# Second and fourth layer norms reworked: row sums from the residual adds, centred squares and row scaling on ScalarE, single-buffered statistics

A Trainium2 kernel in raw Bass, reviewed for correctness before it was run.

## The reference

~~~python
import numpy as np
import jax
import jax.numpy as jnp
def _softmax(x, axis=-1):
    return jax.nn.softmax(x, axis=axis)
def _gelu(x):
    return jax.nn.gelu(x, approximate=True)
def _silu(x):
    return jax.nn.silu(x)
def _sigmoid(x):
    return jax.nn.sigmoid(x)
def _layernorm(x, axis=-1, eps=1e-05):
    m = jnp.mean(x, axis=axis, keepdims=True)
    v = jnp.var(x, axis=axis, keepdims=True)
    return (x - m) / jnp.sqrt(v + eps)
def _scatter_add(tgt, idx, src, axis=0):
    return tgt.at[idx].add(src)
def _segment_sum(src, seg, n):
    return jax.ops.segment_sum(src, seg, n)
kernel_name = 'mk_adj_ffn_d2_adj_r2_287ffd'
def setup_inputs(seed: int=0):
    np.random.seed(seed)
    _w = jnp.asarray
    def _rec_inputs():
        import jax
        import jax.numpy as jnp
        _gk = jax.random.key(seed)
        x = -0.0003929 + 0.9999 * jax.random.normal(jax.random.fold_in(_gk, 1), (32, 256, 256), jnp.float32)
        _w = (1.0 + jnp.arange(256, dtype=jnp.float32)) ** (-0.5)
        _w = _w / _w.mean()
        _pij = jnp.clip(0.0078125 * _w[:, None] * _w[None, :], 0.0, 1.0)
        _a = jax.random.uniform(jax.random.fold_in(_gk, 2), (256, 256)) < _pij
        _a = jnp.logical_or(_a, jnp.eye(256, dtype=bool))
        _af = _a.astype(jnp.float32)
        _af = _af * jax.random.uniform(jax.random.fold_in(_gk, 3), (256, 256), jnp.float32, 0.05, 1)
        adj = _af
        return (x, adj)
    x, adj = _rec_inputs()
    def _L0_gnn_setup():
        import jax, jax.numpy as jnp
        import numpy as np
        B, N, D, O = (8, 2048, 256, 256)
        key = jax.random.key(seed)
        k1, k2, k3, k4 = jax.random.split(key, 4)
        x = jax.random.normal(k1, (B, N, D), dtype=jnp.float32)
        adj = jax.random.uniform(k2, (N, N), dtype=jnp.float32)
        weight = jax.random.normal(k3, (D, O), dtype=jnp.float32) * 0.02
        bias = jax.random.normal(k4, (O,), dtype=jnp.float32) * 0.02
        return {'x': x, 'adj': adj, 'weight': weight, 'bias': bias}
    _L0_gnn_all = _L0_gnn_setup()
    _L0_gnn_in = {k: v for k, v in _L0_gnn_all.items() if k in ('weight', 'bias')}
    del _L0_gnn_all
    def _L0_ffn_setup():
        import jax, jax.numpy as jnp
        import numpy as np
        FP8_MAX = 448.0
        K, N = (256, 256)
        key = jax.random.key(seed)
        kx, kw = jax.random.split(key)
        x = jax.random.normal(kx, (8, 4096, K), dtype=jnp.float32)
        weight = jax.random.normal(kw, (K, N), dtype=jnp.float32) * 0.02
        return {'x': x, 'weight': weight}
    _L0_ffn_all = _L0_ffn_setup()
    _L0_ffn_in = {k: v for k, v in _L0_ffn_all.items() if k in ('weight',)}
    del _L0_ffn_all
    def _L1_gnn_setup():
        import jax, jax.numpy as jnp
        import numpy as np
        B, N, D = (8, 1024, 256)
        key = jax.random.key(seed)
        k1, k2, k3, k4, k5 = jax.random.split(key, 5)
        neuron_states = jax.random.normal(k1, (B, N, D), dtype=jnp.float32)
        adjacency = jax.random.randint(k2, (N, N), 0, 2).astype(jnp.float32)
        scale = 1.0 / np.sqrt(D)
        Wq = jax.random.normal(k3, (D, D), dtype=jnp.float32) * scale
        Wk = jax.random.normal(k4, (D, D), dtype=jnp.float32) * scale
        Wv = jax.random.normal(k5, (D, D), dtype=jnp.float32) * scale
        return {'neuron_states': neuron_states, 'adjacency': adjacency, 'Wq': Wq, 'Wk': Wk, 'Wv': Wv}
    _L1_gnn_all = _L1_gnn_setup()
    _L1_gnn_in = {k: v for k, v in _L1_gnn_all.items() if k in ('Wq', 'Wk', 'Wv')}
    del _L1_gnn_all
    def _L1_ffn_setup():
        import jax, jax.numpy as jnp
        import numpy as np
        MARK_AX = 0
        OP_MUL = 1
        OPCODE_BASE = 2
        ALU_LO, ALU_HI = (64, 80)
        AX_CARRY_LO, AX_CARRY_HI = (96, 112)
        OUTPUT_LO, OUTPUT_HI = (128, 144)
        NIB_A, NIB_B, RESULT, OP_START = (0, 1, 2, 3)
        GE_DIM = 160
        N_POS = 8
        N_LAYERS = 7
        OPCODE = 27
        def _decode_nibble(x16):
            return jnp.argmax(x16 > 0.5, axis=-1).astype(x16.dtype)
        key = jax.random.key(seed)
        k1, k2, k3 = jax.random.split(key, 3)
        x_bd = jax.random.uniform(k1, (4, 4096, 256), dtype=jnp.float32)
        W = jax.random.normal(k2, (N_LAYERS, GE_DIM, GE_DIM), dtype=jnp.float32) * 0.05
        b = jax.random.normal(k3, (N_LAYERS, GE_DIM), dtype=jnp.float32) * 0.01
        return {'x_bd': x_bd, 'W': W, 'b': b}
    _L1_ffn_all = _L1_ffn_setup()
    _L1_ffn_in = {k: v for k, v in _L1_ffn_all.items() if k in ('W', 'b')}
    del _L1_ffn_all
    return {'x': x, 'adj': adj, 'L0_gnn_weight': _L0_gnn_in['weight'], 'L0_gnn_bias': _L0_gnn_in['bias'], 'L0_ffn_weight': _L0_ffn_in['weight'], 'L1_gnn_Wq': _L1_gnn_in['Wq'], 'L1_gnn_Wk': _L1_gnn_in['Wk'], 'L1_gnn_Wv': _L1_gnn_in['Wv'], 'L1_ffn_W': _L1_ffn_in['W'], 'L1_ffn_b': _L1_ffn_in['b']}
def reference(x, adj, L0_gnn_weight, L0_gnn_bias, L0_ffn_weight, L1_gnn_Wq, L1_gnn_Wk, L1_gnn_Wv, L1_ffn_W, L1_ffn_b):
    import jax
    import jax.numpy as jnp
    def _L0_gnn_ref(x, adj, weight, bias):
        import jax, jax.numpy as jnp
        import numpy as np
        B, N, D, O = (8, 2048, 256, 256)
        y = jnp.einsum('nm,bmd->bnd', adj, x)
        out = jnp.einsum('bnd,do->bno', y, weight) + bias
        return out
    def _L0_ffn_ref(x, weight):
        import jax, jax.numpy as jnp
        import numpy as np
        FP8_MAX = 448.0
        K, N = (256, 256)
        B, S, _ = x.shape
        x2d = x.reshape(-1, K)
        x_amax = jnp.max(jnp.abs(x2d))
        x_scale = FP8_MAX / jnp.maximum(x_amax, 1e-12)
        x_fp8 = jnp.clip(x2d * x_scale, -FP8_MAX, FP8_MAX).astype(jnp.float8_e4m3fn)
        w_amax = jnp.max(jnp.abs(weight))
        w_scale = FP8_MAX / jnp.maximum(w_amax, 1e-12)
        w_fp8 = jnp.clip(weight.T * w_scale, -FP8_MAX, FP8_MAX).astype(jnp.float8_e4m3fn)
        res = jnp.matmul(x_fp8.astype(jnp.float32), w_fp8.astype(jnp.float32).T)
        out = res * (1.0 / x_scale * (1.0 / w_scale))
        return out.reshape(B, S, N).astype(x.dtype)
    def _L1_gnn_ref(neuron_states, adjacency, Wq, Wk, Wv):
        import jax, jax.numpy as jnp
        import numpy as np
        B, N, D = (8, 1024, 256)
        q = jnp.einsum('bnd,ed->bne', neuron_states, Wq)
        k = jnp.einsum('bnd,ed->bne', neuron_states, Wk)
        v = jnp.einsum('bnd,ed->bne', neuron_states, Wv)
        rel = jnp.einsum('bnd,bmd->bnm', q, k)
        rel = adjacency.T[None, :, :] * rel
        rel = rel / jnp.linalg.norm(rel, axis=2, keepdims=True)
        return jnp.einsum('bnm,bmd->bnd', rel, v)
    def _L1_ffn_ref(x_bd, W, b):
        import jax, jax.numpy as jnp
        import numpy as np
        MARK_AX = 0
        OP_MUL = 1
        OPCODE_BASE = 2
        ALU_LO, ALU_HI = (64, 80)
        AX_CARRY_LO, AX_CARRY_HI = (96, 112)
        OUTPUT_LO, OUTPUT_HI = (128, 144)
        NIB_A, NIB_B, RESULT, OP_START = (0, 1, 2, 3)
        GE_DIM = 160
        N_POS = 8
        N_LAYERS = 7
        OPCODE = 27
        def _decode_nibble(x16):
            return jnp.argmax(x16 > 0.5, axis=-1).astype(x16.dtype)
        B, S, D = x_bd.shape
        mask = (x_bd[..., MARK_AX] >= 0.5) & (x_bd[..., OP_MUL] >= 0.5)
        a_lo = _decode_nibble(x_bd[..., ALU_LO:ALU_LO + 16])
        a_hi = _decode_nibble(x_bd[..., ALU_HI:ALU_HI + 16])
        b_lo = _decode_nibble(x_bd[..., AX_CARRY_LO:AX_CARRY_LO + 16])
        b_hi = _decode_nibble(x_bd[..., AX_CARRY_HI:AX_CARRY_HI + 16])
        op_val = x_bd[..., OPCODE_BASE + OPCODE]
        x_ge = jnp.zeros((B, S, N_POS, GE_DIM), dtype=x_bd.dtype)
        x_ge = x_ge.at[..., 0, NIB_A].set(a_lo)
        x_ge = x_ge.at[..., 1, NIB_A].set(a_hi)
        x_ge = x_ge.at[..., 0, NIB_B].set(b_lo)
        x_ge = x_ge.at[..., 1, NIB_B].set(b_hi)
        x_ge = x_ge.at[..., :, OP_START + OPCODE].set(op_val[..., None])
        h = x_ge
        for i in range(N_LAYERS):
            h = jnp.einsum('bspd,ed->bspe', h, W[i]) + b[i]
            if i < N_LAYERS - 1:
                h = jax.nn.relu(h)
        res_lo = jnp.clip(jnp.round(h[..., 0, RESULT]), 0, 15).astype(jnp.int32)
        res_hi = jnp.clip(jnp.round(h[..., 1, RESULT]), 0, 15).astype(jnp.int32)
        m = mask[..., None].astype(x_bd.dtype)
        add_lo = 2.0 * jax.nn.one_hot(res_lo, 16, dtype=x_bd.dtype) * m
        add_hi = 2.0 * jax.nn.one_hot(res_hi, 16, dtype=x_bd.dtype) * m
        out = x_bd.at[..., OUTPUT_LO:OUTPUT_LO + 16].add(add_lo)
        out = out.at[..., OUTPUT_HI:OUTPUT_HI + 16].add(add_hi)
        return out
    x = x + _L0_gnn_ref(_layernorm(x, axis=-1), adj, L0_gnn_weight, L0_gnn_bias)
    x = x + _L0_ffn_ref(_layernorm(x, axis=-1), L0_ffn_weight)
    x = x + _L1_gnn_ref(_layernorm(x, axis=-1), adj, L1_gnn_Wq, L1_gnn_Wk, L1_gnn_Wv)
    x = x + _L1_ffn_ref(_layernorm(x, axis=-1), L1_ffn_W, L1_ffn_b)
    return x
_drawn_inputs = setup_inputs
def setup_inputs(seed=0):
    import zlib
    import numpy as np
    out = dict(_drawn_inputs(seed))
    spreads = {}
    factors = {}
    for name, (base, spread) in spreads.items():
        noise = np.random.default_rng([zlib.crc32(name.encode()), seed]).standard_normal(out[name].shape)
        drawn = base * np.exp(spread * noise) if base else spread * noise
        out[name] = jnp.asarray(drawn.astype(out[name].dtype))
    for name, factor in factors.items():
        out[name] = (out[name] * factor).astype(out[name].dtype)
    return out
~~~

## The kernel before

This version passed the check below.

Parts that the change does not touch are left out, as marked.

~~~python
from contextlib import ExitStack
import concourse.bass as bass
from concourse import mybir
from concourse.alu_op_type import AluOpType as ALU
ACT = mybir.ActivationFunctionType
AX = mybir.AxisListType
F32 = mybir.dt.float32
BF16 = mybir.dt.bfloat16
I32 = mybir.dt.int32
P = 128
EPS = 1e-5
FP8_MAX = 448.0
AMAX_FLOOR = 1e-12
MAGIC_SHIFT = float(1 << 20)
MIN_NORMAL = 2.0 ** -6
EXPONENT_BITS = 0x7F800000
HALF_BIT = 0x00400000
INT_MAGIC = float(1 << 23)
MARK_COL, MUL_COL, OPCODE_COL = 0, 1, 29
NIBBLES_COL, NIBBLES = 64, 4
OUTPUT_COL, OUTPUT_W = 128, 32
NIB = 16
GE_A, GE_B, GE_OP, GE_RESULT = 0, 1, 30, 2
N_POS_USED = 2
# ... lines 25 to 34 left out
def adj_ffn_kernel(nc, x, adj, adj_turned, gnn_w, gnn_b, ffn_w, wq, wk, wv_turned, mlp, layers, ge, out):
    B, N, D = x.shape
    LAYERS, GE = layers, ge
    NT = N // P
    DT = D // P
    TILES = B * NT
    UB = 2
    UT = UB * NT
    UNITS = B // UB
    UW = UT * D
    BW = NT * D
    REM = GE - P
    CHUNKS = P // REM
    CW = 512
    SLOTS = CW * CHUNKS // N_POS_USED // P
    HALF = SLOTS // 2
    BLOCKS = TILES // SLOTS
    HID = LAYERS - 2
    RELUS = LAYERS - 1
    NF = NIBBLES + 1
    x_rows = x.rearrange("b (h p) d -> p (b h) d", p=P)
    out_rows = out.rearrange("b (h p) d -> p (b h) d", p=P)
    with ExitStack() as ctx:
        def sb(name, shape, dt=F32):
            return ctx.enter_context(nc.sbuf_tensor(name, shape, dt))
        def sem(name):
            return ctx.enter_context(nc.semaphore(name))
        x_all = sb("x_all", [P, TILES, D])
        xn_all = sb("xn_all", [P, TILES, D])
        ident = sb("ident", [P, P])
        ident_bf = sb("ident_bf", [P, P], BF16)
        eps = sb("eps", [P, 1])
        ones = sb("ones", [P, TILES])
        adj_nat = sb("adj_nat", [P, NT, N])
        adj_t = sb("adj_t", [P, NT, N])
        gnn_w_sb = sb("gnn_w_sb", [P, DT, D])
        ffn_w_sb = sb("ffn_w_sb", [P, DT, D])
        ffn_wq = sb("ffn_wq", [P, DT, D], BF16)
# ... lines 73 to 88 left out
        iota_up = sb("iota_up", [P, NIB])
        buf_w = sb("buf_w", [P, UW])
        buf_m = sb("buf_m", [P, UW])
        buf_t = sb("buf_t", [P, UW])
        buf_n = sb("buf_n", [P, UW])
        buf_1 = sb("buf_1", [P, UW])
        buf_2 = sb("buf_2", [P, UW])
        buf_3 = sb("buf_3", [P, UW])
        buf_4 = sb("buf_4", [P, UW])
        buf_5 = sb("buf_5", [P, UW])
        q_rows = sb("q_rows", [P, UT, D], BF16)
        q_t = sb("q_t", [P, UB, DT, N], BF16)
        stats = sb("stats", [P, 2, UT, 6])
        mv = sb("mv", [P, 2, UT, 2])
        std = sb("std", [P, 4, UT])
        rstd = sb("rstd", [P, 4, UT])
        amax_u = sb("amax_u", [P, UNITS])
        amax_p = sb("amax_p", [P, 2])
        amax = sb("amax", [P, 2])
        fscale = sb("fscale", [P, 2])
        fscale_up = sb("fscale_up", [P, 1])
        finv = sb("finv", [P, 2])
        fout = sb("fout", [P, 1])
        most = sb("most", [P, 1])
        most_i = sb("most_i", [P, 1], I32)
        found = sb("found", [P, N_POS_USED, SLOTS])
        psum = ctx.enter_context(nc.psum_tensor("psum", [P, 8, 512], F32))
# ... lines 116 to 124 left out
        rel_t = buf_4[:].rearrange("p (b m n) -> p b m n", b=UB, m=NT)
        rel_sq = buf_5[:].rearrange("p (b m n) -> p b m n", b=UB, m=NT)
        hit = wq_sb[:].rearrange("p e d -> p (e d)")[:, 0:UT * NIBBLES * NIB].rearrange("p (t i) -> p t i", t=UT)
        code = wk_sb[:].rearrange("p e d -> p (e d)")[:, 0:TILES * NIBBLES].rearrange("p (t g) -> p t g", g=NIBBLES)
        feats = gnn_w_sb[:].rearrange("p e d -> p (e d)")[:, 0:NF * TILES].rearrange("p (f t) -> p f t", f=NF)
        free = ffn_w_sb[:].rearrange("p e d -> p (e d)")
        mask = free[:, 0:2 * TILES].rearrange("p (a t) -> p a t", a=2)
        pos, slot_of, spread_r = (free[:, i * TILES:(i + 1) * TILES] for i in (2, 3, 4))
        digit = free[:, 5 * TILES:(5 + N_POS_USED) * TILES].rearrange("p (t a) -> p t a", a=N_POS_USED)
        f_rows = buf_w[:].rearrange("p (s f) -> p s f", f=P)
        f_t = buf_m[:].rearrange("p (h c) -> p h c", h=2)
        hid = [buf_1[:, 0:CW], buf_1[:, CW:2 * CW], buf_2[:, 0:CW], buf_2[:, CW:2 * CW]]
        hid_r = [buf_3[:, 0:CW], buf_5[:, 0:CW]]
        last_sb = buf_3[:, CW:2 * CW]
        sel = buf_4[:, 0:SLOTS * TILES].rearrange("p (s t) -> p s t", s=SLOTS)
        prod = buf_4[:, SLOTS * TILES:2 * SLOTS * TILES]
        onehot = xn_all[:, 0:TILES * OUTPUT_W // D, :].rearrange("p a b -> p (a b)")
        def unit(buf, k):
            return buf[:, bass.ds(UT * k, UT), :] if not isinstance(k, int) else buf[:, UT * k:UT * (k + 1), :]
        def half(buf, k, b):
            t = UT * k + NT * b
            return buf[:, bass.ds(t, NT), :] if not isinstance(k, int) else buf[:, t:t + NT, :]
        def column(buf, k):
            return buf[:, bass.ds(k, 1)] if not isinstance(k, int) else buf[:, k:k + 1]
        def after(k, first=0):
            return k >= first if isinstance(k, int) else True
        x_loaded = [sem("x_loaded_even"), sem("x_loaded_odd")]
        adj_loaded, gnn_loaded, ffn_loaded = sem("adj_loaded"), sem("gnn_loaded"), sem("ffn_loaded")
        att_loaded, mlp_loaded = sem("att_loaded"), sem("mlp_loaded")
        consts_ready, zeros_ready = sem("consts_ready"), sem("zeros_ready")
        ident_ready = sem("ident_ready")
        ln_stats = [sem(f"ln{i}_stats") for i in range(4)]
        ln_moments = [sem(f"ln{i}_moments") for i in range(4)]
        ln_std = [sem(f"ln{i}_std") for i in range(4)]
        ln_rstd = [sem(f"ln{i}_rstd") for i in range(4)]
        ln_rows = [sem(f"ln{i}_rows") for i in range(4)]
        y_done, y_moved, gnn_done, bias_added = sem("y_done"), sem("y_moved"), sem("gnn_done"), sem("bias_added")
        x1_added, amax_seen = sem("x1_added"), sem("amax_seen")
        prep_done, prep_moved = sem("prep_done"), sem("prep_moved")
        amax_parts, amax_ready, scale_step, scales_ready = (
            sem("amax_parts"), sem("amax_ready"), sem("scale_step"), sem("scales_ready"))
        wq_step, ffn_wq_ready = sem("wq_step"), sem("ffn_wq_ready")
        scaled_ready, exponent_ready, magic_ready = sem("scaled_ready"), sem("exponent_ready"), sem("magic_ready")
        summed_ready, q_ready = sem("summed_ready"), sem("q_ready")
# ... lines 169 to 191 left out
        Y, G = (1, 2), (3, 4)
        QT, QK, FFN, VB, REL, XT, ATT, SS = 0, (1, 2), (3, 4), (5, 6), (1, 2), (3, 4), (5, 6), 7
        PREP = 7
        MAIN, RB, LAST, FT = (1, 2, 3, 4), 5, 0, (6, 7)
        block = ctx.enter_context(nc.Block())
        @block.sync
        def _(sp):
            for par in range(2):
                sp.dma_start(unit(x_all, par), unit(x_rows, par)).then_inc(x_loaded[par], 16)
            with sp.Fori(1, UNITS // 2) as j:
                for par in range(2):
                    sp.wait_ge(x_loaded[par], 16 * j)
                    stand_alone(sp, "sp")
                    sp.dma_start(unit(x_all, 2 * j + par), unit(x_rows, 2 * j + par)).then_inc(x_loaded[par], 16)
            def store(k):
                sp.wait_ge(base_ready, k + 1)
                stand_alone(sp, "sp")
                if after(k, 1):
                    sp.wait_ge(base_left, 16 * k)
                    sp.wait_ge(base_right, 16 * k)
                stand_alone(sp, "sp")
                sp.dma_start(unit(out_rows, k)[:, :, 0:OUTPUT_COL],
                             unit(x_all, k)[:, :, 0:OUTPUT_COL]).then_inc(base_left, 16)
                sp.dma_start(unit(out_rows, k)[:, :, OUTPUT_COL + OUTPUT_W:D],
                             unit(x_all, k)[:, :, OUTPUT_COL + OUTPUT_W:D]).then_inc(base_right, 16)
            store(0)
            with sp.Fori(1, UNITS) as k:
                store(k)
            sp.wait_ge(final_ready, 1)
            sp.dma_start(out_rows[:, :, OUTPUT_COL:OUTPUT_COL + OUTPUT_W],
                         x_all[:, :, OUTPUT_COL:OUTPUT_COL + OUTPUT_W]).then_inc(output_stored, 16)
            sp.wait_ge(base_left, 16 * UNITS)
            sp.wait_ge(base_right, 16 * UNITS)
            sp.wait_ge(output_stored, 16)
        @block.gpsimd
        def _(pool):
            pool.memset(ident[:], 0.0).then_inc(zeros_ready, 1)
            pool.wait_ge(zeros_ready, 1)
            pool.affine_select(out=ident[:], in_=ident[:], compare_op=ALU.not_equal, fill=1.0, base=0,
                               pattern=[[-1, P]], channel_multiplier=1).then_inc(ident_ready, 1)
            pool.memset(eps[:], EPS)
            pool.memset(ones[:], 1.0).then_inc(consts_ready, 1)
            pool.wait_ge(ident_ready, 1)
# ... lines 235 to 241 left out
            def add_bias(k):
                pool.wait_ge(ln_rows[0], k + 1)
                pool.tensor_tensor(unit(x_all, k), unit(x_all, k),
                                   bias_bc.unsqueeze(1).to_broadcast([P, UT, D]), ALU.add).then_inc(bias_added, 1)
            with pool.Fori(0, UNITS) as k:
                add_bias(k)
            pool.wait_ge(amax_parts, 2)
            pool.partition_all_reduce(amax[:], amax_p[:], P, bass.bass_isa.ReduceOp.max).then_inc(amax_ready, 1)
            with pool.Fori(0, UNITS) as k:
                pool.wait_ge(ln_rows[3], k + 1)
                pool.tensor_tensor(unit(x_all, k), unit(x_all, k), unit(xn_all, k), ALU.add).then_inc(base_ready, 1)
            pool.memset(buf_w[:], 0.0).then_inc(f_zeroed, 1)
            pool.wait_ge(counted, 1)
            pool.partition_all_reduce(most[:], pos[:, TILES - 1:TILES], P, bass.bass_isa.ReduceOp.max).then_inc(most_ready, 1)
        @block.scalar
        def _(act):
            def load(dst, src, s):
                act.dma_start(dst, src).then_inc(s, 16)
            def rows(w):
                return w.rearrange("(t p) d -> p t d", p=P)
            load(adj_t[:], rows(adj_turned), adj_loaded)
            load(gnn_w_sb[:], rows(gnn_w), gnn_loaded)
            load(bias_bc, gnn_b.partition_broadcast(P), gnn_loaded)
            load(ffn_w_sb[:], rows(ffn_w), ffn_loaded)
            load(adj_nat[:], rows(adj), att_loaded)
            for dst, src in ((wq_sb, wq), (wk_sb, wk), (wv_t, wv_turned)):
                load(dst[:], rows(src), att_loaded)
            load(mlp_sb[:], mlp, mlp_loaded)
            def root(n, k, src=None):
                act.wait_ge(ln_moments[n], k + 1)
                act.activation(std[:, n], mv[:, n % 2, :, 1], ACT.Sqrt, bias=eps[:, 0:1]).then_inc(ln_std[n], 1)
            act.wait_ge(consts_ready, 1)
            root(0, 0)
            def phase_a(k, par, last=False):
                if not last:
                    root(0, k + 1)
                for b in range(UB):
                    act.wait_ge(y_done, UB * k + b + 1)
                    act.copy(y_t[par][:, b].rearrange("p e n -> p (e n)"), psum[:, Y[b], :]).then_inc(y_moved, 1)
                if after(k, 1):
                    root(1, k - 1)
            phase_a(0, 0)
            phase_a(1, 1)
            with act.Fori(1, UNITS // 2 - 1) as j:
                for par in range(2):
                    phase_a(2 * j + par, par)
            phase_a(UNITS - 2, 0)
            phase_a(UNITS - 1, 1, last=True)
            root(1, UNITS - 1)
            act.wait_ge(prep_done, 1)
            act.copy(qk_w[:].rearrange("p e d -> p (e d)"), psum[:, PREP, :]).then_inc(prep_moved, 1)
            def scale_up(k):
                if after(k, 1):
                    act.wait_ge(q_ready, k)
                act.activation(buf_w[:], unit(xn_all, k).rearrange("p t d -> p (t d)"), ACT.Copy,
                               scale=fscale_up[:, 0:1]).then_inc(scaled_ready, 1)
            def move_q(k):
                act.wait_ge(q_turned, k + 1)
                act.copy(q_t[:].rearrange("p b e n -> p (b e n)"), psum[:, QT, :].bitcast(BF16)).then_inc(q_t_ready, 1)
            def move_xt(k):
                for b in range(UB):
# ... lines 303 to 315 left out
            def root_norm(k):
                act.wait_ge(ss_done, k + 1)
                act.activation(std[:, 0], psum[:, SS, 0:UT], ACT.Sqrt).then_inc(norm_ready, 1)
            act.wait_ge(scales_ready, 1)
            scale_up(0)
            scale_up(1)
            move_q(0)
            root(2, 0)
            move_xt(0)
            def phase_b(k, final=None):
                nxt = final is None or final < UNITS - 1
                nxt2 = final is None or final < UNITS - 2
                if nxt:
                    move_q(k + 1)
                if after(k, 1):
                    root(3, k - 1)
                move_qk(k)
                if nxt2:
                    scale_up(k + 2)
                move_v(k, 0)
                if nxt:
                    root(2, k + 1)
                move_v(k, 1)
                square_rel(k)
                if nxt:
                    move_xt(k + 1)
                root_norm(k)
            phase_b(0)
            with act.Fori(1, UNITS - 2) as k:
                phase_b(k)
            phase_b(UNITS - 2, UNITS - 2)
            phase_b(UNITS - 1, UNITS - 1)
            root(3, UNITS - 1)
            act.wait_ge(mlp_loaded, 16)
            def relu(dst, src, bias, s):
                act.activation(dst, src, ACT.Relu, bias=bias).then_inc(s, 1)
            def mlp_block(j):
                for h in range(2):
                    act.wait_ge(f_turned, 2 * j + h + 1)
                    act.copy(f_t[:, h, :], psum[:, FT[h], :]).then_inc(f_t_ready, 1)
                for l in range(RELUS):
                    act.wait_ge(rem_done, RELUS * j + l + 1)
                    relu(hid_r[l % 2], psum[:, RB, :], b_rem[:, l:l + 1], hid_r_ready)
                    for c in range(0, CHUNKS, 2):
                        act.wait_ge(main_done[c], RELUS * j + l + 1)
                        relu(hid[c], psum[:, MAIN[c], :], b_main[:, l:l + 1], hid_ready[c])
                act.wait_ge(last_done, j + 1)
                act.activation(last_sb, psum[:, LAST, :], ACT.Identity, bias=b_out[:, 0:1]).then_inc(last_ready, 1)
            mlp_block(0)
            act.wait_ge(most_int, 1)
# ... lines 366 to 370 left out
        def _(pe):
            pe.wait_ge(adj_loaded, 16)
            pe.wait_ge(gnn_loaded, 32)
            def y_part(k, par):
                pe.wait_ge(ln_rows[0], k + 1)
                for b in range(UB):
                    if after(k, 1):
                        pe.wait_ge(y_moved, UB * (k - 1) + b + 1)
                    for e in range(DT):
# ... lines 380 to 384 left out
            def gnn_part(k, par):
                for b in range(UB):
                    pe.wait_ge(y_moved, UB * k + b + 1)
                    if after(k, 1):
                        pe.wait_ge(x1_added, UB * (k - 1) + b + 1)
                    for h in range(NT):
                        for e in range(DT):
                            mm = pe.matmul(psum[:, G[b], h * D:(h + 1) * D],
                                           y_t[par][:, b, e, h * P:(h + 1) * P], gnn_w_sb[:, e, :],
                                           start=e == 0, stop=e == DT - 1)
                    mm.then_inc(gnn_done, 1)
# ... lines 396 to 409 left out
            def turn_q(k):
                pe.wait_ge(q_ready, k + 1)
                if after(k, 1):
                    pe.wait_ge(q_t_ready, k)
                bank = psum[:, QT, :].bitcast(BF16)
# ... lines 415 to 420 left out
            def ffn(k):
                pe.wait_ge(q_t_ready, k + 1)
                for b in range(UB):
                    if after(k, 1):
                        pe.wait_ge(xt_moved, UB * (k - 1) + b + 1)
                    for h in range(NT):
# ... lines 427 to 430 left out
            def turn_x(k):
                pe.wait_ge(ln_rows[2], k + 1)
                for b in range(UB):
                    for e in range(DT):
# ... lines 435 to 438 left out
            def qk(k):
                pe.wait_ge(xt_moved, UB * (k + 1))
                for o in range(DT):
                    if after(k, 1):
                        pe.wait_ge(rel_masked, UB * (k - 1) + o + 1)
                    for e in range(DT):
# ... lines 445 to 447 left out
            def values(k):
                for b in range(UB):
                    if after(k, 1):
                        pe.wait_ge(x3_added, UB * (k - 1) + b + 1)
                    for m in range(NT):
# ... lines 453 to 473 left out
            def sum_squares(k):
                pe.wait_ge(sq_ready, UB * (k + 1))
                if after(k, 1):
                    pe.wait_ge(norm_ready, k)
                for b in range(UB):
# ... lines 479 to 485 left out
            pe.wait_ge(consts_ready, 2)
            pe.wait_ge(x1_added, UB * UNITS)
            pe.wait_ge(ffn_wq_ready, 1)
            turn_q(0)
# ... lines 490 to 551 left out
                mm.then_inc(last_turned, 1)
            mlp_block(0)
            pe.wait_ge(most_int, 1)
            n = pe.value_load(most_i[0:1, 0:1])
            with pe.Fori(1, BLOCKS) as j:
                with pe.If(SLOTS * j < n):
                    mlp_block(j)
        @block.vector
        def _(dve):
            def moments(n, k):
                stand_alone(dve, "dve")
                for i in range(UT):
                    ins = dve.bn_stats(stats[:, n % 2, i], tile_of(x_all, k, i))
                ins.then_inc(ln_stats[n], 1)
                dve.wait_ge(ln_stats[n], k + 1)
                stand_alone(dve, "dve")
                for i in range(UT):
                    ins = dve.bn_aggr(mv[:, n % 2, i], stats[:, n % 2, i])
                ins.then_inc(ln_moments[n], 1)
            def tile_of(buf, k, i):
                return buf[:, UT * k + i, :]
            def normalise(n, k, dst):
                dve.wait_ge(ln_std[n], k + 1)
                dve.reciprocal(rstd[:, n], std[:, n]).then_inc(ln_rstd[n], 1)
                dve.wait_ge(ln_rstd[n], k + 1)
                for i in range(UT):
                    ins = dve.tensor_scalar(dst(i), tile_of(x_all, k, i), mv[:, n % 2, i, 0:1], rstd[:, n, i:i + 1],
                                            ALU.subtract, ALU.mult)
                ins.then_inc(ln_rows[n], 1)
            dve.wait_ge(ffn_loaded, 16)
            dve.tensor_reduce(amax_p[:, 1:2], ffn_w_sb[:].rearrange("p e d -> p (e d)"), AX.X, ALU.max,
                              apply_absolute_value=True).then_inc(amax_parts, 1)
            def first_norm(k, par, j):
                dve.wait_ge(x_loaded[par], 16 * (j + 1))
                moments(0, k)
            def first_rows(k, par):
                if after(k, 2):
                    dve.wait_ge(y_done, UB * (k - 1))
                normalise(0, k, lambda i: xn_a[par][:, i, :])
            def add_gnn(k):
                dve.wait_ge(bias_added, k + 1)
                for b in range(UB):
                    dve.wait_ge(gnn_done, UB * k + b + 1)
                    dve.tensor_tensor(half(x_all, k, b), psum[:, G[b], :].rearrange("p (h d) -> p h d", h=NT),
                                      half(x_all, k, b), ALU.add).then_inc(x1_added, 1)
                dve.wait_ge(x1_added, UB * (k + 1))
            def see_amax(k):
                dve.wait_ge(ln_rows[1], k + 1)
                dve.tensor_reduce(column(amax_u, k), unit(xn_all, k).rearrange("p t d -> p (t d)"), AX.X, ALU.max,
                                  apply_absolute_value=True).then_inc(amax_seen, 1)
            def phase_a(k, par, j, nxt=True):
                if nxt:
                    first_norm(k + 1, 1 - par, j + par)
                if after(k, 2):
                    see_amax(k - 2)
                if nxt:
                    first_rows(k + 1, 1 - par)
                if after(k, 1):
                    add_gnn(k - 1)
                    moments(1, k - 1)
                    normalise(1, k - 1, lambda i: tile_of(xn_all, k - 1, i))
            first_norm(0, 0, 0)
            first_rows(0, 0)
            phase_a(0, 0, 0)
            phase_a(1, 1, 0)
            with dve.Fori(1, UNITS // 2 - 1) as j:
                for par in range(2):
                    phase_a(2 * j + par, par, j)
            phase_a(UNITS - 2, 0, UNITS // 2 - 1)
            phase_a(UNITS - 1, 1, UNITS // 2 - 1, nxt=False)
            phase_a(UNITS, 0, UNITS // 2, nxt=False)
            see_amax(UNITS - 1)
            dve.wait_ge(amax_seen, UNITS)
            dve.tensor_reduce(amax_p[:, 0:1], amax_u[:], AX.X, ALU.max).then_inc(amax_parts, 1)
            dve.wait_ge(amax_ready, 1)
            dve.wait_ge(consts_ready, 3)
            dve.tensor_scalar(amax[:], amax[:], AMAX_FLOOR, None, ALU.max).then_inc(scale_step, 1)
            dve.wait_ge(scale_step, 1)
            dve.reciprocal(finv[:], amax[:]).then_inc(scale_step, 1)
            dve.wait_ge(scale_step, 2)
            dve.tensor_scalar(fscale[:], finv[:], FP8_MAX, None, ALU.mult).then_inc(scale_step, 1)
            dve.wait_ge(scale_step, 3)
            dve.tensor_scalar(fscale_up[:], fscale[:, 0:1], MAGIC_SHIFT, None, ALU.mult).then_inc(scales_ready, 1)
            dve.reciprocal(finv[:], fscale[:]).then_inc(scale_step, 1)
            dve.wait_ge(scale_step, 4)
            dve.tensor_tensor(fout[:], finv[:, 0:1], finv[:, 1:2], ALU.mult).then_inc(scale_step, 1)
            def exponents(m, w):
                return dve.tensor_scalar(m.bitcast(I32), w.bitcast(I32), EXPONENT_BITS, HALF_BIT,
                                         ALU.bitwise_and, ALU.bitwise_or)
            def at_least(m):
                return dve.tensor_scalar(m, m, 1.5 * MIN_NORMAL * MAGIC_SHIFT, None, ALU.max)
            def quantise(k):
                src = unit(xn_all, k).rearrange("p t d -> p (t d)")
                dve.wait_ge(scaled_ready, k + 1)
                exponents(buf_m[:], buf_w[:]).then_inc(exponent_ready, 1)
# ... lines 647 to 649 left out
                dve.scalar_tensor_tensor(out=buf_t[:], in0=src, scalar=fscale[:, 0:1], in1=buf_m[:],
                                         op0=ALU.mult, op1=ALU.add).then_inc(summed_ready, 1)
                dve.wait_ge(summed_ready, k + 1)
                if after(k, 1):
                    dve.wait_ge(q_turned, k)
                dve.tensor_tensor(q_rows[:].rearrange("p t d -> p (t d)"), buf_t[:], buf_m[:],
# ... lines 656 to 658 left out
            wa, wb, wc = (b[:, 0:DT * D] for b in (buf_1, buf_2, buf_3))
            dve.tensor_scalar(wa, w_flat, fscale[:, 1:2], MAGIC_SHIFT, ALU.mult, ALU.mult).then_inc(wq_step, 1)
            dve.wait_ge(wq_step, 1)
            exponents(wb, wa).then_inc(wq_step, 1)
# ... lines 663 to 665 left out
            dve.scalar_tensor_tensor(out=wc, in0=w_flat, scalar=fscale[:, 1:2], in1=wb,
                                     op0=ALU.mult, op1=ALU.add).then_inc(wq_step, 1)
            dve.wait_ge(wq_step, 4)
            dve.tensor_tensor(ffn_wq[:].rearrange("p e d -> p (e d)"), wc, wb, ALU.subtract).then_inc(ffn_wq_ready, 1)
            def add_ffn(k):
                for b in range(UB):
                    dve.wait_ge(ffn_done, UB * k + b + 1)
                    dve.scalar_tensor_tensor(out=half(x_all, k, b), in0=psum[:, FFN[b], :].rearrange("p (h d) -> p h d", h=NT),
                                             scalar=fout[:, 0:1], in1=half(x_all, k, b),
                                             op0=ALU.mult, op1=ALU.add).then_inc(x2_added, 1)
                dve.wait_ge(x2_added, UB * (k + 1))
            def mask_relations(k):
                for b in range(UB):
                    dve.wait_ge(rel_done, UB * k + b + 1)
                    dve.tensor_tensor(rel_t[:, b], psum[:, REL[b], :].rearrange("p (m n) -> p m n", m=NT), adj_nat[:],
                                      ALU.mult).then_inc(rel_masked, 1)
            def add_att(k):
                dve.wait_ge(norm_ready, k + 1)
                dve.reciprocal(rstd[:, 0], std[:, 0]).then_inc(inv_ready, 1)
                dve.wait_ge(inv_ready, k + 1)
                for b in range(UB):
                    dve.wait_ge(att_done, UB * k + b + 1)
                    for h in range(NT):
                        i = b * NT + h
                        ins = dve.scalar_tensor_tensor(
                            out=tile_of(x_all, k, i), in0=psum[:, ATT[b], h * D:(h + 1) * D],
                            scalar=rstd[:, 0, i:i + 1], in1=tile_of(x_all, k, i), op0=ALU.mult, op1=ALU.add)
                    ins.then_inc(x3_added, 1)
                dve.wait_ge(x3_added, UB * (k + 1))
            def nibbles(k):
                dve.wait_ge(ln_rows[3], k + 1)
                dve.scalar_tensor_tensor(
                    out=hit, in0=unit(xn_all, k)[:, :, NIBBLES_COL:NIBBLES_COL + NIBBLES * NIB], scalar=0.5,
                    in1=iota_down[:].unsqueeze(1).to_broadcast([P, UT, NIBBLES * NIB]),
                    op0=ALU.is_gt, op1=ALU.mult).then_inc(hits_ready, 1)
                dve.wait_ge(hits_ready, k + 1)
                dve.tensor_reduce(unit(code, k), hit.rearrange("p t (g i) -> p t g i", g=NIBBLES),
                                  AX.X, ALU.max).then_inc(codes_ready, 1)
            def finish(k):
                add_att(k)
                moments(3, k)
            def fourth_rows(k):
                normalise(3, k, lambda i: tile_of(xn_all, k, i))
            dve.wait_ge(scale_step, 5)
            add_ffn(0)
            moments(2, 0)
            normalise(2, 0, lambda i: xn_b[:, i, :])
            quantise(1)
            def phase_b(k, final=None):
                nxt = final is None or final < UNITS - 1
                nxt2 = final is None or final < UNITS - 2
                if after(k, 1):
                    finish(k - 1)
                if nxt:
                    add_ffn(k + 1)
                    moments(2, k + 1)
                if after(k, 1):
                    fourth_rows(k - 1)
                if nxt:
                    normalise(2, k + 1, lambda i: xn_b[:, i, :])
                if after(k, 1):
                    nibbles(k - 1)
                mask_relations(k)
                if nxt2:
                    quantise(k + 2)
            phase_b(0)
            with dve.Fori(1, UNITS - 2) as k:
                phase_b(k)
            phase_b(UNITS - 2, UNITS - 2)
            phase_b(UNITS - 1, UNITS - 1)
            finish(UNITS - 1)
            fourth_rows(UNITS - 1)
            nibbles(UNITS - 1)
            def xn_col(c):
                return xn_all[:, :, c]
            dve.tensor_scalar(mask[:, 0], xn_col(MUL_COL), 0.5, None, ALU.is_ge).then_inc(mask_step, 1)
            dve.wait_ge(mask_step, 1)
            dve.scalar_tensor_tensor(out=mask[:, 1], in0=xn_col(MARK_COL), scalar=0.5, in1=mask[:, 0],
                                     op0=ALU.is_ge, op1=ALU.mult).then_inc(mask_step, 1)
            dve.wait_ge(mask_step, 2)
            dve.tensor_tensor_scan(pos, ones[:], mask[:, 1], 0.0, ALU.mult, ALU.add).then_inc(counted, 1)
            dve.wait_ge(counted, 1)
            dve.tensor_tensor(slot_of, pos, mask[:, 1], ALU.mult).then_inc(slots_step, 1)
            dve.wait_ge(codes_ready, UNITS)
            by_tile = feats[:, 0:NIBBLES, :].rearrange("p f t -> p t f")
            dve.tensor_scalar(by_tile, code, -1.0, float(NIB), ALU.mult, ALU.add).then_inc(feats_step, 1)
            dve.wait_ge(feats_step, 1)
            dve.scalar_tensor_tensor(out=by_tile, in0=code, scalar=0.0, in1=by_tile,
                                     op0=ALU.is_gt, op1=ALU.mult).then_inc(feats_step, 1)
            dve.tensor_copy(feats[:, NIBBLES, :], xn_col(OPCODE_COL)).then_inc(feats_step, 1)
            dve.memset(digit, 0.0).then_inc(digit_zeroed, 1)
# ... lines 757 to 762 left out
            def mlp_block(j):
                if after(j, 1):
                    dve.wait_ge(f_turned, 2 * j)
                slots = iota_slot[:, bass.ds(SLOTS * j, SLOTS)] if not isinstance(j, int) else iota_slot[:, 0:SLOTS]
                dve.tensor_tensor(sel, slot_of.unsqueeze(1).to_broadcast([P, SLOTS, TILES]),
                                  slots.unsqueeze(2).to_broadcast([P, SLOTS, TILES]), ALU.is_equal).then_inc(selected, 1)
# ... lines 769 to 771 left out
                for f in range(NF):
                    if f:
                        dve.wait_ge(product, steps * j + 2 * f)
                    elif after(j, 1):
                        dve.wait_ge(f_ready, j)
                    dve.tensor_tensor(prod_s, sel, feats[:, f, :].unsqueeze(1).to_broadcast([P, SLOTS, TILES]),
                                      ALU.mult).then_inc(product, 1)
                    dve.wait_ge(product, steps * j + 2 * f + 1)
                    dve.tensor_reduce(f_rows[:, :, f:f + 1], prod_s, AX.X,
                                      ALU.add).then_inc(product if f < NF - 1 else f_ready, 1)
                for l in range(RELUS):
                    for c in range(1, CHUNKS, 2):
                        dve.wait_ge(main_done[c], RELUS * j + l + 1)
                        dve.tensor_scalar(hid[c], psum[:, MAIN[c], :], b_main[:, l:l + 1], 0.0,
                                          ALU.add, ALU.max).then_inc(hid_ready[c], 1)
                dve.wait_ge(last_turned, j + 1)
                got = psum[:, FT[0], :].rearrange("p (s c r) -> p s c r", c=CHUNKS, r=REM)[:, :, :, 0]
                into = found[:].rearrange("p a (h s) -> p s h a", h=2)
                for a in range(N_POS_USED):
                    ins = dve.tensor_scalar(into[:, :, :, a], got[:, :, a:CHUNKS:N_POS_USED], 0.0, float(NIB - 1), ALU.max, ALU.min)
                ins.then_inc(clip_step, 1)
                dve.wait_ge(clip_step, 3 * j + 1)
                dve.tensor_scalar(found[:], found[:], INT_MAGIC, INT_MAGIC, ALU.add, ALU.subtract).then_inc(clip_step, 1)
                dve.wait_ge(clip_step, 3 * j + 2)
                dve.tensor_scalar(found[:], found[:], 1.0, None, ALU.add).then_inc(clip_step, 1)
                dve.wait_ge(clip_step, 3 * j + 3)
                prod_t = prod.rearrange("p (t s) -> p t s", s=SLOTS)
                for a in range(N_POS_USED):
                    if after(j, 1) or a:
                        dve.wait_ge(spread_sum, N_POS_USED * j + a)
                    else:
                        dve.wait_ge(digit_zeroed, 1)
                    dve.tensor_tensor(prod_t, sel.rearrange("p s t -> p t s"),
                                      found[:, a, :].unsqueeze(1).to_broadcast([P, TILES, SLOTS]),
                                      ALU.mult).then_inc(spread_step, 1)
                    dve.wait_ge(spread_step, 2 * (N_POS_USED * j + a) + 1)
                    dve.tensor_reduce(spread_r.unsqueeze(2), prod_t, AX.X, ALU.add).then_inc(spread_step, 1)
                    dve.wait_ge(spread_step, 2 * (N_POS_USED * j + a) + 2)
                    dve.tensor_tensor(digit[:, :, a], digit[:, :, a], spread_r, ALU.add).then_inc(spread_sum, 1)
            mlp_block(0)
            dve.wait_ge(most_int, 1)
# ... lines 813 to 823 left out
            dve.wait_ge(final_step, 1)
            cols = x_all[:, :, OUTPUT_COL:OUTPUT_COL + OUTPUT_W]
            dve.scalar_tensor_tensor(out=cols, in0=onehot.rearrange("p (t c) -> p t c", t=TILES), scalar=2.0, in1=cols,
                                     op0=ALU.mult, op1=ALU.add).then_inc(final_ready, 1)
def lay_out_mlp(w, b):
    import numpy as np
# ... lines 830 to 857 left out
def kernel(x, adj, L0_gnn_weight, L0_gnn_bias, L0_ffn_weight, L1_gnn_Wq, L1_gnn_Wk, L1_gnn_Wv, L1_ffn_W, L1_ffn_b):
# ... lines 859 to 870 left out
    args = [nc.dram_tensor(name, a.shape, mybir.dt.from_np(a.dtype), kind="ExternalInput").ap()
            for name, a in laid.items()]
    out = nc.dram_tensor("out", x.shape, F32, kind="ExternalOutput").ap()
# ... lines 874 to 876 left out
~~~

## The change

The change takes work off VectorE for the second and fourth layer norms. The residual adds now also produce row sums through `accum_out`. ScalarE squares the centred rows with an accumulator to get the variance, then writes the normalised rows as `rstd * x + shift`. `bn_stats` and `bn_aggr` remain only for the first and third norms, so `stats` and `mv` lose their second half, and the VectorE order is rearranged to hide the ScalarE latency.

~~~diff
--- before.py
+++ after.py
@@ -97,10 +97,14 @@
         buf_4 = sb("buf_4", [P, UW])
         buf_5 = sb("buf_5", [P, UW])
         q_rows = sb("q_rows", [P, UT, D], BF16)
         q_t = sb("q_t", [P, UB, DT, N], BF16)
-        stats = sb("stats", [P, 2, UT, 6])
-        mv = sb("mv", [P, 2, UT, 2])
+        stats = sb("stats", [P, UT, 6])
+        mv = sb("mv", [P, UT, 2])
+        sums = sb("sums", [P, UT])
+        squares = sb("squares", [P, UT])
+        nmean = sb("nmean", [P, UT])
+        shift = sb("shift", [P, UT])
         std = sb("std", [P, 4, UT])
         rstd = sb("rstd", [P, 4, UT])
         amax_u = sb("amax_u", [P, UNITS])
         amax_p = sb("amax_p", [P, 2])
@@ -137,8 +141,9 @@
         hid_r = [buf_3[:, 0:CW], buf_5[:, 0:CW]]
         last_sb = buf_3[:, CW:2 * CW]
         sel = buf_4[:, 0:SLOTS * TILES].rearrange("p (s t) -> p s t", s=SLOTS)
         prod = buf_4[:, SLOTS * TILES:2 * SLOTS * TILES]
+        spare = gnn_w_sb[:, 1, :]
         onehot = xn_all[:, 0:TILES * OUTPUT_W // D, :].rearrange("p a b -> p (a b)")
         def unit(buf, k):
             return buf[:, bass.ds(UT * k, UT), :] if not isinstance(k, int) else buf[:, UT * k:UT * (k + 1), :]
         def half(buf, k, b):
@@ -152,8 +157,10 @@
         adj_loaded, gnn_loaded, ffn_loaded = sem("adj_loaded"), sem("gnn_loaded"), sem("ffn_loaded")
         att_loaded, mlp_loaded = sem("att_loaded"), sem("mlp_loaded")
         consts_ready, zeros_ready = sem("consts_ready"), sem("zeros_ready")
         ident_ready = sem("ident_ready")
+        ln_squares = [sem(f"ln{i}_squares") for i in range(4)]
+        ln_shift = [sem(f"ln{i}_shift") for i in range(4)]
         ln_stats = [sem(f"ln{i}_stats") for i in range(4)]
         ln_moments = [sem(f"ln{i}_moments") for i in range(4)]
         ln_std = [sem(f"ln{i}_std") for i in range(4)]
         ln_rstd = [sem(f"ln{i}_rstd") for i in range(4)]
@@ -268,9 +275,23 @@
                 load(dst[:], rows(src), att_loaded)
             load(mlp_sb[:], mlp, mlp_loaded)
             def root(n, k, src=None):
                 act.wait_ge(ln_moments[n], k + 1)
-                act.activation(std[:, n], mv[:, n % 2, :, 1], ACT.Sqrt, bias=eps[:, 0:1]).then_inc(ln_std[n], 1)
+                act.activation(std[:, n], mv[:, :, 1], ACT.Sqrt, bias=eps[:, 0:1]).then_inc(ln_std[n], 1)
+            def spread(n, k):
+                act.wait_ge(ln_moments[n], k + 1)
+                for i in range(UT):
+                    ins = act.activation(buf_5[:, 0:D] if n == 1 else spare, x_all[:, UT * k + i, :], ACT.Square,
+                                         bias=nmean[:, i:i + 1], accum_out=squares[:, i:i + 1])
+                ins.then_inc(ln_squares[n], 1)
+                act.wait_ge(ln_squares[n], k + 1)
+                act.activation(std[:, n], squares[:], ACT.Sqrt, scale=1.0 / D, bias=eps[:, 0:1]).then_inc(ln_std[n], 1)
+            def scale_rows(n, k):
+                act.wait_ge(ln_shift[n], k + 1)
+                for i in range(UT):
+                    ins = act.activation(xn_all[:, UT * k + i, :], x_all[:, UT * k + i, :], ACT.Identity,
+                                         scale=rstd[:, n, i:i + 1], bias=shift[:, i:i + 1])
+                ins.then_inc(ln_rows[n], 1)
             act.wait_ge(consts_ready, 1)
             root(0, 0)
             def phase_a(k, par, last=False):
                 if not last:
@@ -278,17 +299,19 @@
                 for b in range(UB):
                     act.wait_ge(y_done, UB * k + b + 1)
                     act.copy(y_t[par][:, b].rearrange("p e n -> p (e n)"), psum[:, Y[b], :]).then_inc(y_moved, 1)
                 if after(k, 1):
-                    root(1, k - 1)
+                    spread(1, k - 1)
+                    scale_rows(1, k - 1)
             phase_a(0, 0)
             phase_a(1, 1)
             with act.Fori(1, UNITS // 2 - 1) as j:
                 for par in range(2):
                     phase_a(2 * j + par, par)
             phase_a(UNITS - 2, 0)
             phase_a(UNITS - 1, 1, last=True)
-            root(1, UNITS - 1)
+            spread(1, UNITS - 1)
+            scale_rows(1, UNITS - 1)
             act.wait_ge(prep_done, 1)
             act.copy(qk_w[:].rearrange("p e d -> p (e d)"), psum[:, PREP, :]).then_inc(prep_moved, 1)
             def scale_up(k):
                 if after(k, 1):
@@ -327,10 +350,12 @@
                 nxt2 = final is None or final < UNITS - 2
                 if nxt:
                     move_q(k + 1)
                 if after(k, 1):
-                    root(3, k - 1)
+                    spread(3, k - 1)
                 move_qk(k)
+                if after(k, 1):
+                    scale_rows(3, k - 1)
                 if nxt2:
                     scale_up(k + 2)
                 move_v(k, 0)
                 if nxt:
@@ -344,9 +369,10 @@
             with act.Fori(1, UNITS - 2) as k:
                 phase_b(k)
             phase_b(UNITS - 2, UNITS - 2)
             phase_b(UNITS - 1, UNITS - 1)
-            root(3, UNITS - 1)
+            spread(3, UNITS - 1)
+            scale_rows(3, UNITS - 1)
             act.wait_ge(mlp_loaded, 16)
             def relu(dst, src, bias, s):
                 act.activation(dst, src, ACT.Relu, bias=bias).then_inc(s, 1)
             def mlp_block(j):
@@ -560,25 +586,34 @@
         def _(dve):
             def moments(n, k):
                 stand_alone(dve, "dve")
                 for i in range(UT):
-                    ins = dve.bn_stats(stats[:, n % 2, i], tile_of(x_all, k, i))
+                    ins = dve.bn_stats(stats[:, i], tile_of(x_all, k, i))
                 ins.then_inc(ln_stats[n], 1)
                 dve.wait_ge(ln_stats[n], k + 1)
                 stand_alone(dve, "dve")
                 for i in range(UT):
-                    ins = dve.bn_aggr(mv[:, n % 2, i], stats[:, n % 2, i])
+                    ins = dve.bn_aggr(mv[:, i], stats[:, i])
                 ins.then_inc(ln_moments[n], 1)
             def tile_of(buf, k, i):
                 return buf[:, UT * k + i, :]
             def normalise(n, k, dst):
                 dve.wait_ge(ln_std[n], k + 1)
                 dve.reciprocal(rstd[:, n], std[:, n]).then_inc(ln_rstd[n], 1)
                 dve.wait_ge(ln_rstd[n], k + 1)
                 for i in range(UT):
-                    ins = dve.tensor_scalar(dst(i), tile_of(x_all, k, i), mv[:, n % 2, i, 0:1], rstd[:, n, i:i + 1],
+                    ins = dve.tensor_scalar(dst(i), tile_of(x_all, k, i), mv[:, i, 0:1], rstd[:, n, i:i + 1],
                                             ALU.subtract, ALU.mult)
                 ins.then_inc(ln_rows[n], 1)
+            def mean(n, k):
+                dve.tensor_scalar(nmean[:], sums[:], -1.0 / D, None, ALU.mult).then_inc(ln_moments[n], 1)
+            def scale_and_shift(n, k):
+                dve.wait_ge(ln_std[n], k + 1)
+                dve.reciprocal(rstd[:, n], std[:, n]).then_inc(ln_rstd[n], 1)
+                dve.wait_ge(ln_rstd[n], k + 1)
+                if after(k, 1):
+                    dve.wait_ge(ln_rows[n], k)
+                dve.tensor_tensor(shift[:], nmean[:], rstd[:, n], ALU.mult).then_inc(ln_shift[n], 1)
             dve.wait_ge(ffn_loaded, 16)
             dve.tensor_reduce(amax_p[:, 1:2], ffn_w_sb[:].rearrange("p e d -> p (e d)"), AX.X, ALU.max,
                               apply_absolute_value=True).then_inc(amax_parts, 1)
             def first_norm(k, par, j):
@@ -591,26 +626,31 @@
             def add_gnn(k):
                 dve.wait_ge(bias_added, k + 1)
                 for b in range(UB):
                     dve.wait_ge(gnn_done, UB * k + b + 1)
-                    dve.tensor_tensor(half(x_all, k, b), psum[:, G[b], :].rearrange("p (h d) -> p h d", h=NT),
-                                      half(x_all, k, b), ALU.add).then_inc(x1_added, 1)
+                    for h in range(NT):
+                        i = b * NT + h
+                        ins = dve.scalar_tensor_tensor(
+                            out=tile_of(x_all, k, i), in0=psum[:, G[b], h * D:(h + 1) * D], scalar=1.0,
+                            in1=tile_of(x_all, k, i), op0=ALU.mult, op1=ALU.add, accum_out=sums[:, i:i + 1])
+                    ins.then_inc(x1_added, 1)
                 dve.wait_ge(x1_added, UB * (k + 1))
             def see_amax(k):
                 dve.wait_ge(ln_rows[1], k + 1)
                 dve.tensor_reduce(column(amax_u, k), unit(xn_all, k).rearrange("p t d -> p (t d)"), AX.X, ALU.max,
                                   apply_absolute_value=True).then_inc(amax_seen, 1)
             def phase_a(k, par, j, nxt=True):
                 if nxt:
                     first_norm(k + 1, 1 - par, j + par)
+                if nxt:
+                    first_rows(k + 1, 1 - par)
+                if after(k, 1):
+                    add_gnn(k - 1)
+                    mean(1, k - 1)
                 if after(k, 2):
                     see_amax(k - 2)
-                if nxt:
-                    first_rows(k + 1, 1 - par)
-                if after(k, 1):
-                    add_gnn(k - 1)
-                    moments(1, k - 1)
-                    normalise(1, k - 1, lambda i: tile_of(xn_all, k - 1, i))
+                if after(k, 1):
+                    scale_and_shift(1, k - 1)
             first_norm(0, 0, 0)
             first_rows(0, 0)
             phase_a(0, 0, 0)
             phase_a(1, 1, 0)
@@ -688,9 +728,10 @@
                     for h in range(NT):
                         i = b * NT + h
                         ins = dve.scalar_tensor_tensor(
                             out=tile_of(x_all, k, i), in0=psum[:, ATT[b], h * D:(h + 1) * D],
-                            scalar=rstd[:, 0, i:i + 1], in1=tile_of(x_all, k, i), op0=ALU.mult, op1=ALU.add)
+                            scalar=rstd[:, 0, i:i + 1], in1=tile_of(x_all, k, i), op0=ALU.mult, op1=ALU.add,
+                            accum_out=sums[:, i:i + 1])
                     ins.then_inc(x3_added, 1)
                 dve.wait_ge(x3_added, UB * (k + 1))
             def nibbles(k):
                 dve.wait_ge(ln_rows[3], k + 1)
@@ -702,11 +743,9 @@
                 dve.tensor_reduce(unit(code, k), hit.rearrange("p t (g i) -> p t g i", g=NIBBLES),
                                   AX.X, ALU.max).then_inc(codes_ready, 1)
             def finish(k):
                 add_att(k)
-                moments(3, k)
-            def fourth_rows(k):
-                normalise(3, k, lambda i: tile_of(xn_all, k, i))
+                mean(3, k)
             dve.wait_ge(scale_step, 5)
             add_ffn(0)
             moments(2, 0)
             normalise(2, 0, lambda i: xn_b[:, i, :])
@@ -719,9 +758,9 @@
                 if nxt:
                     add_ffn(k + 1)
                     moments(2, k + 1)
                 if after(k, 1):
-                    fourth_rows(k - 1)
+                    scale_and_shift(3, k - 1)
                 if nxt:
                     normalise(2, k + 1, lambda i: xn_b[:, i, :])
                 if after(k, 1):
                     nibbles(k - 1)
@@ -733,9 +772,9 @@
                 phase_b(k)
             phase_b(UNITS - 2, UNITS - 2)
             phase_b(UNITS - 1, UNITS - 1)
             finish(UNITS - 1)
-            fourth_rows(UNITS - 1)
+            scale_and_shift(3, UNITS - 1)
             nibbles(UNITS - 1)
             def xn_col(c):
                 return xn_all[:, :, c]
             dve.tensor_scalar(mask[:, 0], xn_col(MUL_COL), 0.5, None, ALU.is_ge).then_inc(mask_step, 1)
~~~

## The check

The check is the build for the chip, then a run in the instruction-level simulator with its race detector on. The run must end, and the outputs must be finite and agree with the reference within bounds. The ways it can end:

A. it passes
B. a data race: two accesses to the same memory (SBUF, PSUM or DRAM) that nothing orders, a PSUM bank conflict among them
C. a semaphore race: a wait that different increments can meet, or an increment or clear that is not ordered with a wait and can change what the wait sees
D. deadlock or hang: instructions wait on each other for ever, whether the build finds the cycle, the simulator stops, or the run times out
E. NaN or inf turns up in an output or on the way
F. wrong values: finite, but they differ from the reference by more than the check allows
G. a read of memory that was never written or still holds another tile's data, or an access out of bounds
H. the build refuses the kernel: no space, an operand or instruction that the hardware rules do not allow, or a check of the builder such as low-precision accumulation
I. the chip stops the program with an error

## The review, before the run

Sizes: B=32, N=D=256, so UT=4, UB=2, UNITS=16.

**Statistics chain, norms 1 and 3**
- `sums`: VectorE writes it in `add_gnn`/`add_att`. `mean` reads it after `dve.wait_ge(x1_added, UB * (k + 1))` or the `x3_added` twin. Each still gets one increment per b, after h=1, so PE's waits on them keep their counts.
- `nmean`: ScalarE reads it behind `ln_moments[n] >= k+1`. The next `mean` follows `scale_and_shift`, which waited on `ln_std[n]`, incremented after the squares.
- `squares`: the Sqrt reads it after `act.wait_ge(ln_squares[n], k + 1)`. The next `spread` comes after `scale_rows`, whose `ln_shift` wait lies behind that Sqrt.
- `rstd[:, n]`: the reciprocal overwrites it before the `ln_rows` wait. `ln_std[n] >= k+1` comes from `spread(n,k)`, which ScalarE issues after `scale_rows(n,k-1)`, so the old readers are done.
- `shift`: protected by `dve.wait_ge(ln_rows[n], k)`. On the first phase-b loop trip this waits for 0 and passes. For norm 3, unit 0, `see_amax(15)` already waited for `ln_rows[1] >= 16`.

**Single-buffered `stats`/`mv`**
- Phase a uses them only for n=0 and phase b only for n=2. Each `normalise` waits on `ln_std` and precedes the next `moments` on VectorE, so ScalarE's read of `mv[:, :, 1]` is over.

**Rows**
- `xn_all` now has ScalarE as writer. `see_amax`, `nibbles` and the Pool add all wait on `ln_rows`. `scale_up` follows `scales_ready`, which lies behind all `ln_rows[1]`.
- Pool's later add, the one that raises `base_ready`, overwrites `x_all` only after `ln_rows[3]`, so ScalarE's reads have finished.

**Scratch**
- `spare` is flat columns 256–511 of `gnn_w_sb`. PE's last read is `gnn_part(15)`, which `x1_added` places before phase b.
- `feats` covers columns 0–319 and so overlaps 64 columns. It is written after `nibbles(15)`, hence after `ln_rows[3] >= 16` and after the last `spread`.
- `buf_5[:, 0:D]` becomes `rel_sq` only in phase b.

**Deadlock, phase a**
- In trip k VectorE runs first norm and rows of k+1, `add_gnn(k-1)`, `mean`, `see_amax(k-2)`, `scale_and_shift(k-1)`.
- ScalarE runs `root(0,k+1)`, the y copies, `spread(k-1)`, `scale_rows(k-1)`.
- `see_amax(k-2)` needs ScalarE's trip k-1, which on VectorE needs nothing later than trip k-1. There is no cycle.

**Deadlock, phase b**
- `scale_rows(3,k-1)` now sits before `move_v(k,0)`, and it depends on `add_ffn(k+1)` through VectorE order.
- `ffn(k+1)` needs `move_q(k+1)`, issued earlier on ScalarE, and `xt_moved` of unit k from the previous trip.
- PE's attention work that needs v also needs `rel_masked(k)`, which follows `add_ffn(k+1)`, so it cannot stand ahead of `ffn(k+1)`.
- The tail is balanced: n=3 runs for units 0–13 in the trips up to k=14, for 14 in trip 15, and for 15 after it.

**Numerics and legality**
- The variance is a centred two-pass sum in fp32 with `scale=1.0 / D` and eps. Identity with pointer scale and bias gives (x−mean)·rstd.
- The add reads one PSUM input and one SBUF input. The new tiles are [P,4], offset by the halved `stats` and `mv`.

**Least trust**
- Four back-to-back Square activations write the same 256 scratch columns with no wait between them. Nothing reads them and ScalarE is a strict FIFO according to the Trainium skill (PSUM), so the result is harmless. A detector that demands a semaphore even for same-engine write-after-write would object.
- The definitions of `xn_a`, `y_t` and `bias_bc` are not shown. If one of them lies in the first 256 columns of `buf_5`, the phase-a scratch would collide with it. `rel_sq` and `hid_r` are the visible users, and both come later.

Chances: A 70%, B 13%, C 1%, D 3%, E 1%, F 5%, G 1%, H 5%, I 1%.

Forecast: A

## The result

The version failed with a data race.

~~~text
RaceCondition: Single-core race (core 0)
WRITE(buf_5) without proper synchronization with prior op WRITE(buf_5) which is Activation instruction #17, but this WRITE is only synchronized with Activation instructions through #14.
Prior Instruction I-234 : ACT Activation wait:S[ln1_moments]>=1 out=[dt.float32@buf_5_set:[[1024, 128], [1, 256]], dt.float32@squares_set:[[4, 128], [1, 1]]] in=[dt.float32@x_all_set:[[16384, 128], [1, 256]], dt.float32@nmean_set:[[4, 128], [1, 1]], 1, 0] func=ActivationFunctionType.Square 
Current Instruction I-235 : ACT Activation out=[dt.float32@buf_5_set:[[1024, 128], [1, 256]], dt.float32@squares_set+1:[[4, 128], [1, 1]]] in=[dt.float32@x_all_set+256:[[16384, 128], [1, 256]], dt.float32@nmean_set+1:[[4, 128], [1, 1]], 1, 0] func=ActivationFunctionType.Square 
~~~

## The repair

A later version passed the same check. Against the failing version:

~~~diff
--- before.py
+++ after.py
@@ -136,19 +136,18 @@
         pos, slot_of, spread_r = (free[:, i * TILES:(i + 1) * TILES] for i in (2, 3, 4))
         digit = free[:, 5 * TILES:(5 + N_POS_USED) * TILES].rearrange("p (t a) -> p t a", a=N_POS_USED)
         f_rows = buf_w[:].rearrange("p (s f) -> p s f", f=P)
         f_t = buf_m[:].rearrange("p (h c) -> p h c", h=2)
         hid = [buf_1[:, 0:CW], buf_1[:, CW:2 * CW], buf_2[:, 0:CW], buf_2[:, CW:2 * CW]]
         hid_r = [buf_3[:, 0:CW], buf_5[:, 0:CW]]
         last_sb = buf_3[:, CW:2 * CW]
         sel = buf_4[:, 0:SLOTS * TILES].rearrange("p (s t) -> p s t", s=SLOTS)
         prod = buf_4[:, SLOTS * TILES:2 * SLOTS * TILES]
-        spare = gnn_w_sb[:, 1, :]
         onehot = xn_all[:, 0:TILES * OUTPUT_W // D, :].rearrange("p a b -> p (a b)")
         def unit(buf, k):
             return buf[:, bass.ds(UT * k, UT), :] if not isinstance(k, int) else buf[:, UT * k:UT * (k + 1), :]
         def half(buf, k, b):
             t = UT * k + NT * b
             return buf[:, bass.ds(t, NT), :] if not isinstance(k, int) else buf[:, t:t + NT, :]
         def column(buf, k):
             return buf[:, bass.ds(k, 1)] if not isinstance(k, int) else buf[:, k:k + 1]
         def after(k, first=0):
@@ -274,19 +273,19 @@
             for dst, src in ((wq_sb, wq), (wk_sb, wk), (wv_t, wv_turned)):
                 load(dst[:], rows(src), att_loaded)
             load(mlp_sb[:], mlp, mlp_loaded)
             def root(n, k, src=None):
                 act.wait_ge(ln_moments[n], k + 1)
                 act.activation(std[:, n], mv[:, :, 1], ACT.Sqrt, bias=eps[:, 0:1]).then_inc(ln_std[n], 1)
             def spread(n, k):
                 act.wait_ge(ln_moments[n], k + 1)
                 for i in range(UT):
-                    ins = act.activation(buf_5[:, 0:D] if n == 1 else spare, x_all[:, UT * k + i, :], ACT.Square,
+                    ins = act.activation(xn_all[:, UT * k + i, :], x_all[:, UT * k + i, :], ACT.Square,
                                          bias=nmean[:, i:i + 1], accum_out=squares[:, i:i + 1])
                 ins.then_inc(ln_squares[n], 1)
                 act.wait_ge(ln_squares[n], k + 1)
                 act.activation(std[:, n], squares[:], ACT.Sqrt, scale=1.0 / D, bias=eps[:, 0:1]).then_inc(ln_std[n], 1)
             def scale_rows(n, k):
                 act.wait_ge(ln_shift[n], k + 1)
                 for i in range(UT):
                     ins = act.activation(xn_all[:, UT * k + i, :], x_all[:, UT * k + i, :], ACT.Identity,
                                          scale=rstd[:, n, i:i + 1], bias=shift[:, i:i + 1])
~~~

## Which parts matter

Each of these was run through the same check:

- only the part of the repair at lines 283 to 283 (from `ins = act.activation(buf_5[:, 0:D] if n == 1 else spare, x_all[:, UT *`) of the failing version: passed the check

## Why

The fault is the throw-away destination in `spread`:

`ins = act.activation(buf_5[:, 0:D] if n == 1 else spare, x_all[:, UT * k + i, :], ACT.Square,`

The loop runs UT=4 times. Input row, bias column and `squares` column move with `i`, but the main output does not. For n=1 all four activations write `buf_5[:, 0:D]`. The only increment, `ins.then_inc(ln_squares[n], 1)`, sits on the last of them, and no wait stands inside the loop. Four writes to the same bytes are therefore ordered by nothing but their place in ScalarE's queue, and the detector does not accept that.

The message fits the first call, `spread(1, 0)` in `phase_a(1, 1)`. The prior instruction reads `x_all` at offset 0, writes `squares` at offset 0 and carries the wait `ln1_moments>=1`, so it is i=0. The current one has `x_all_set+256` and `squares_set+1` and no wait, so it is i=1. Both write `[1, 256]` of `buf_5`.

The numbers in the message can be counted if the nine DMA issues on the ScalarE queue are included and counting starts at 1:
- the loads are #1 to #9, and `root(0, 0)` is #10;
- `phase_a(0, 0)` gives `root(0, 1)` #11 and two copies, #12 and #13;
- `phase_a(1, 1)` gives `root(0, 2)` #14, copies #15 and #16, and the first Square #17.

ScalarE knows #14 to be complete through VectorE. In its trip k=1, `first_rows(2, 0)` waits for `ln_std[0] >= 3`, which `root(0, 2)` raises. After that `mean(1, 0)` raises `ln_moments[1]`, on which the first Square waits. Nothing after that wait tells ScalarE that #17 has finished. The numbering is an inference, but both figures agree with it.

The repair sends each square to `xn_all[:, UT * k + i, :]`, so the four writes touch four different rows. Those rows are overwritten afterwards by `scale_rows`. That second write is ordered: the last Square raises `ln_squares`, the Sqrt waits for it and raises `ln_std`, VectorE waits for that and raises `ln_shift`, and `scale_rows` waits for `ln_shift`. For n=3 the old contents of those rows have already served the quantisation of that unit. The repair therefore removes the overlap between the squares instead of hiding it, and it needs no added wait.

The run with this one line alone passed, so it is sufficient. Deleting `spare = gnn_w_sb[:, 1, :]` only tidies up a name that is no longer used.

The same line also held the n=3 case, where all four squares go to `spare`. It has the same shape, but the run stopped at n=1, so no run shows a report for it. Whether a wait between the squares would also pass was not run.

## On a chip

Harm on a chip is unlikely, and most likely only the checker objects. In the code shown nothing reads the squares left in `buf_5[:, 0:D]`, and the sums that matter go to separate `squares` columns, read after the `ln_squares` wait. The Trainium skill's PSUM page also describes ScalarE's queue as strict FIFO, but no chip run of this kernel is shown.

## The review in hindsight

The review found the exact place and named it as least trusted: "Four back-to-back Square activations write the same 256 scratch columns with no wait between them." It then dismissed the place with "Nothing reads them and ScalarE is a strict FIFO according to the Trainium skill (PSUM), so the result is harmless." That answers whether the values are right, but the check runs with a race detector on, where unordered overlapping writes can count even if nobody reads them. The review even wrote that a detector demanding "a semaphore even for same-engine write-after-write would object", yet gave B 13% and forecast A.

It rated the race unlikely without checking in the code whether queue order satisfies this detector. The passing version pointed the other way. Pool waits on its own `zeros_ready` between `memset` and `affine_select` on `ident`. VectorE waits on its own `x1_added`, `scale_step` and `product` before touching what it has just written. Apart from PE's matmuls that accumulate into one PSUM slice, as in `gnn_part`, the other loops shown with a single increment on the last instruction, such as `bn_stats` into `stats[:, n % 2, i]`, write a different slice each trip. `spread` was the loop that broke this pattern.

Its scratch section compared `spare` and `buf_5` with their other users, but not with the next trip of the same loop. Its ordering of the statistics, rows and semaphores was not contradicted by the run with one line changed.

## What to carry to other kernels

When an instruction is used only for its accumulator output, its main output is still a write and must be checked like any other. In a loop with one increment on the last instruction, accumulating matmuls aside, see whether every output moves with the index, or whether a wait for the earlier trip's completion separates the trips. Place in ScalarE's queue did not count as ordering between these writes for this race detector, even for bytes that nothing reads. Where rows that will be overwritten later behind a semaphore chain serve as scratch distinct for each trip, as in this repair, check also that their old contents have no reader left.
